# A change to a kernel

A Trainium2 kernel in raw Bass. Each change is traced through the code before it is run; then its result is given, and at the end why.

## The inputs

From the reference program:

~~~python
kernel_name = 'mk_seq_preln_d1_jaxref_r4_95ad8f'
~~~

The reference program's inputs, by name, type and shape:

~~~text
L0_attn_hidden_states: float32 [1, 2048, 512]
L0_attn_Wq: float32 [512, 512]
L0_attn_Wk: float32 [512, 512]
L0_attn_Wv: float32 [512, 512]
L0_attn_Wb: float32 [512, 8]
L0_attn_conv_q: float32 [512, 4]
L0_attn_conv_k: float32 [512, 4]
L0_attn_conv_v: float32 [512, 4]
L0_attn_norm_w: float32 [64]
L0_attn_Wo: float32 [512, 512]
L0_ffn_gate_w: float32 [16, 512]
L0_ffn_expert_up_w: float32 [16, 704, 512]
L0_ffn_expert_down_w: float32 [16, 512, 352]
L0_ffn_shared_up_w: float32 [1408, 512]
L0_ffn_shared_down_w: float32 [512, 704]
~~~

## The kernel

This version passes the check below. Parts that the changes do not touch are left out, as marked.

~~~python
from contextlib import ExitStack
import concourse.bass as bass
from concourse import mybir
F32 = mybir.dt.float32
I32 = mybir.dt.int32
ALU = mybir.AluOpType
ACT = mybir.ActivationFunctionType
AX = mybir.AxisListType
P = 128
T, D = 2048, 512
H, DH = 8, 64
NT = T // P
DC = D // P
HH = H // 2
TAPS = 4
HALO = TAPS - 1
LEVELS = 6
E = 16
LN_EPS, L2_EPS, RMS_EPS = 1e-5, 1e-6, 1e-5
I = 352
IC = [P, P, I - 2 * P]
UPW = DC * 2 * I
DNW = len(IC) * D
B = 32
# ... lines 25 to 35 left out
        self.v, self.par = v, par
def wait_tile(eng, sem, tile, per_tile=1, k=None):
    k = per_tile if k is None else k
    eng.wait_ge(sem, tile.v * per_tile + k)
def wait_before(eng, sem, tile, per_tile=1, back=1):
    if isinstance(tile.v, int) and tile.v < back:
        return
    eng.wait_ge(sem, (tile.v - (back - 1)) * per_tile)
class Chain:
    def __init__(self, eng, sem, per_tile):
        self.eng, self.sem, self.n, self.k = eng, sem, per_tile, 0
    def begin(self, tile):
        assert self.k in (0, self.n), (self.k, self.n)
        self.tile, self.k = tile, 0
        self.started = not (isinstance(tile.v, int) and tile.v == 0)
    def done(self, ins):
        ins.then_inc(self.sem, 1)
        self.k += 1
        return self.k
    def wait(self, k=None):
# ... lines 56 to 61 stand in the diff
    step(a(0), b(1), None, None)
    step(b(1), a(2), a(0), None)
    step(a(2), b(3), b(1), a(0))
    step(b(3), a(4), a(2), b(1))
    with eng.Fori(4, NT - 2, 2) as i:
        step(a(i), b(i + 1), b(i - 1), a(i - 2))
        step(b(i + 1), a(i + 2), a(i), b(i - 1))
    step(a(NT - 2), b(NT - 1), b(NT - 3), a(NT - 4))
# ... lines 70 to 76 stand in the diff
        return es.enter_context(nc.semaphore(name))
    ident = sb("ident", [P, P])
    causal = sb("causal", [P, P])
    xor_i, xor_j = sb("xor_i", [P, P], I32), sb("xor_j", [P, P], I32)
    scratch = sb("scratch", [P, 5, P])
    dist, dist_lo, dist_up, ge_a, ge_b = (scratch[:, i] for i in range(5))
    zeros = scratch[:, 0:D // P].rearrange("p c n -> p (c n)")
# ... lines 84 to 88 left out
    w3 = sb("w3", [P, 3, DC, D])
    wb = sb("wb", [P, DC, H])
    cw = sb("cw", [P, 3 * DC, TAPS])
    nw = sb("nw", [P, 1])
    wo = sb("wo", [P, DC, D])
    gw = sb("gw", [P, DC, E])
# ... lines 95 to 102 left out
    tok = sb("tok", [P, 2, D])
    sq = sb("sq", [P, 2, D])
    ss, rqk = sb("ss", [P, 2 * H]), sb("rqk", [P, 2 * H])
    qn = sb("qn", [P, D])
    kn = [sb(f"kn{i}", [P, D]) for i in range(2)]
    nkb = sb("nkb", [P, D])
    vb = [sb(f"vb{i}", [P, D]) for i in range(2)]
    QT, KT, KBT = ([sb(f"{n}{i}", [P, DC, P]) for i in range(2)] for n in ("QT", "KT", "KBT"))
    TiT, PT = ([sb(f"{n}{i}", [P, HH, P]) for i in range(2)] for n in ("TiT", "PT"))
    AB, A5 = ([sb(f"{n}{i}", [P, HH, P]) for i in range(2)] for n in ("AB", "A5"))
    A6 = [sb(f"A6_{i}", [DH, HH, DH]) for i in range(2)]
# ... lines 114 to 123 stand in the diff
    x2n = sb("x2n", [P, D])
    x2g = sb("x2g", [P, DC, P])
    x2r = [sb(f"x2r{i}", [P, D]) for i in range(2)]
    wsh = sb("wsh", [P, UPW + DNW])
    ssg, sa = sb("ssg_t", [P, len(IC), P]), sb("sa_t", [P, len(IC), P])
    def bank(name):
# ... lines 130 to 135 stand in the diff
        "shared_w_loaded", "sh_gate_psum", "sh_silu", "sh_up_psum", "sh_gated", "sh_down_psum", "sh_added"))
    s_st2 = [sem(f"acc_stored{i}") for i in range(2)]
    (s_xload, s_wload, s_wo, s_iota, s_const, s_masks, s_wos, s_S0,
     s_stats, s_r1, s_xn, s_xTp, s_xnT, s_proj, s_raw, s_conv, s_sil, s_bp, s_th, s_beta, s_nbeta,
     s_tokp, s_tok, s_sq, s_vb, s_ss, s_rqk, s_knorm, s_back, s_qkT,
     s_D1, s_AT, s_T0, s_PT, s_Y, s_Ys, s_Z, s_T, s_Rp, s_R, s_Up, s_U, s_Op, s_O, s_Sp, s_S,
     s_so, s_ro, s_on, s_oTp, s_oT, s_yp, s_x2, s_r2, s_x2n, s_x2Tp, s_x2nT, s_lgp, s_lg,
     c_dF, c_dD, c_dB, c_aF, c_init) = (sem(n) for n in (
# ... lines 144 to 166 left out
    def over_heads(ap):
        return ap.unsqueeze(2).to_broadcast([P, H, DH])
    def by_half(buf, hf):
        return buf[:, :].rearrange("p (n f d) -> p f n d", f=2, d=DH)[:, hf]
    def settle(eng):
        eng.nop(nofuse=True)
        eng.wait_ge(s_const, 5)
    def over_mats(ap):
        return ap.unsqueeze(1).to_broadcast([P, HH, P])
    def over_stack(ap):
        return ap.unsqueeze(1).to_broadcast([P, HH, B])
    with nc.Block() as block:
# ... lines 179 to 202 stand in the diff
            for i in range(4):
                sp.dma_start(rows[:, R4 * i:R4 * (i + 1), :], zeros.unsqueeze(1).to_broadcast([P, R4, D]))\
                  .then_inc(s_zeroed, 16)
            sp.wait_ge(s_zeroed, 16 * 4)
            av = acc_d.rearrange("(t p) d -> t p d", p=P)
            def step(t, nxt, prev, old):
                if old:
                    wait_tile(sp, s_hacc, old)
                    sp.dma_start(av[old.v], x2r[old.par][:, :]).then_inc(s_st2[old.par], 16)
            run_tiles(sp, step)
            for par in range(2):
                sp.wait_ge(s_st2[par], 16 * NT // 2)
        @block.gpsimd
        def _(pool):
# ... lines 217 to 250 left out
            def o_rnorm(t):
                wait_tile(pool, s_so, t)
                wait_before(pool, s_on, t)
# ... lines 254 to 258 left out
            def t64_blocks(t, hf):
# ... lines 260 to 262 left out
                for b in range(2):
                    rows = slice(B * b, B * b + B)
                    pool.tensor_copy(T64[hf][rows, :, B * b:B * b + B], Tst[hf][rows, :, :]).then_inc(s_T64, 1)
# ... lines 266 to 281 left out
        def _(act):
# ... lines 283 to 314 left out
            def back_copy(t, i):
# ... lines 316 to 318 left out
                act.activation(dst[:, :, :], mats(pF[i % 2][:, :]), ACT.Copy,
                               scale=DH ** -0.5 if i == 0 else 1.0).then_inc(s_qkT, 1)
            def ab_copy(t, hf):
# ... lines 322 to 324 left out
                for b in range(BLOCKS):
                    rows = slice(B * b, B * b + B)
                    act.activation(AB[hf][rows, :, rows], mats(pZ[hf][rows, :])[:, :, rows], ACT.Copy).then_inc(s_AB, 1)
            def a56_copy(t, hf):
                wait_before(act, s_Z, t, 2 * LEVELS)
                for b in (0, 2):
                    rows, cols = slice(B * b, B * b + B), slice(B * b + B, B * b + 2 * B)
                    act.activation(A5[hf][rows, :, cols], mats(pZ[hf][rows, :])[:, :, cols], ACT.Copy).then_inc(s_AT, 1)
                act.activation(A6[hf][:, :, :], mats(pZ[hf][0:DH, :])[:, :, DH:P], ACT.Copy).then_inc(s_AT, 1)
            def y_copy(t, k, hf):
# ... lines 335 to 341 left out
                elif k == 5:
                    for b in (1, 3):
                        rows, cols = slice(B * b, B * b + B), slice(B * (b - 1), B * b)
                        act.activation(Y5[hf][rows, :, cols], stack(pY[hf][rows, :]), ACT.Copy).then_inc(s_Ys, 1)
                else:
                    act.activation(Y6[hf][DH:P, :, :], mats(pY[hf][DH:P, :])[:, :, 0:DH], ACT.Copy)\
                       .then_inc(s_Ys, 1)
            def u_copy(t):
                wait_tile(act, s_Up, t)
                wait_before(act, s_Sp, t)
                act.activation(U[:, :, :, :], pZT[0][:, :].rearrange("p (f n d) -> p f n d", f=2, d=DH), ACT.Copy)\
# ... lines 353 to 359 stand in the diff
                    act.activation(by_half(osq, hf), o, ACT.Square).then_inc(s_O, 1)
            def oT_copy(t):
                wait_tile(act, s_oTp, t)
                wait_before(act, s_yp, t)
# ... lines 364 to 369 left out
            def keep_x2n(t):
                wait_tile(act, s_x2n, t)
                act.activation(xall[:, t.v, :], x2n[:, :], ACT.Copy).then_inc(s_xkeep, 1)
            def shared_silu(t):
                wait_tile(act, s_hg, t)
                wait_before(act, s_ha, t)
                act.activation(ssg[:, :, :], mats(pZ[0][:, 0:len(IC) * P]), ACT.Silu).then_inc(s_hs, 1)
# ... lines 377 to 420 left out
        def _(pe):
# ... lines 422 to 424 left out
                for c in range(DC):
                    mm = pe.transpose(pF[0][:, c * P:(c + 1) * P], xn[:, c * P:(c + 1) * P], ident[:, :])
                mm.then_inc(s_xTp, 1)
# ... lines 428 to 433 stand in the diff
                    wait_tile(pe, s_xnT, t)
                for c in range(DC):
                    for k in range(DC):
                        mm = pe.matmul(pF[(i + 1) % 2][:, c * P:(c + 1) * P], w3[:, i, k, c * P:(c + 1) * P],
                                       xnT[:, k, :], start=(k == 0), stop=(k == DC - 1))
# ... lines 439 to 444 stand in the diff
                mm.then_inc(s_bp, 1)
            def to_tokens(t, i):
                wait_tile(pe, s_sil, t, 3, i + 1)
# ... lines 448 to 468 left out
            def gram(t, hf):
# ... lines 470 to 474 left out
                for n in range(HH):
                    rows, cols = slice(DH * hf, DH * hf + DH), slice(n * P, (n + 1) * P)
# ... lines 477 to 527 left out
            def state_out(t):
# ... lines 529 to 533 left out
                for hf in range(2):
                    rows = slice(DH * hf, DH * hf + DH)
# ... lines 536 to 547 left out
            def outputs(t, old):
# ... lines 549 to 551 left out
                for hf in range(2):
                    rows = slice(DH * hf, DH * hf + DH)
# ... lines 554 to 558 left out
                for hf in range(2):
                    rows = slice(DH * hf, DH * hf + DH)
# ... lines 561 to 565 left out
            def oT_turn(t, nxt):
                wait_tile(pe, s_on, t)
# ... lines 568 to 572 left out
                mm.then_inc(s_oTp, 1)
            def out_proj(t, nxt):
                wait_tile(pe, s_oT, t)
                if isinstance(t.v, int) and t.v == 0:
                    pe.wait_ge(s_wos, DC)
# ... lines 578 to 583 left out
                mm.then_inc(s_yp, 1)
# ... lines 585 to 599 left out
            def shared_up(t, part):
                if isinstance(t.v, int) and t.v == 0:
                    pe.wait_ge(s_wsh, 3 * 16)
                for c in range(len(IC)):
                    for k in range(DC):
                        lo = 2 * I * k + I * part + P * c
                        mm = pe.matmul(pZ[part][:, c * P:(c + 1) * P], wsh[:, lo:lo + P], x2g[:, k, :],
                                       start=(k == 0), stop=(k == DC - 1))
                mm.then_inc((s_hg, s_hu)[part], 1)
# ... lines 609 to 620 left out
            def shared_down(t, newer):
                wait_tile(pe, s_ha, t)
                if newer:
                    wait_tile(pe, s_x2nT, newer)
                for c in range(len(IC)):
# ... lines 626 to 632 stand in the diff
                if t:
                    gram(t, 0)
                    gram(t, 1)
                    stack_a(t, 0)
# ... lines 637 to 699 left out
        def _(dve):
# ... lines 701 to 709 left out
            for b in range(BLOCKS):
                rows = slice(B * b, B * b + B)
                dve.tensor_copy(dist_st[rows, :], dist_lo[rows, rows]).then_inc(c_init, 1)
                dve.tensor_copy(ident_st[rows, :], ident[rows, rows]).then_inc(c_init, 1)
# ... lines 714 to 724 left out
                    n += 1
            dve.wait_ge(c_init, n)
            dve.memset(zeros, 0.0).then_inc(s_zero, 1)
# ... lines 728 to 737 stand in the diff
                    dve.wait_ge(s_xload, 16 if t.v == 0 else 4 * 16)
                fr.wait(0)
                wait_before(dve, s_xn, t)
                settle(dve)
                a = fr.done(dve.bn_stats(st1[:, :], xall[:, t.v, :]))
                fr.wait(a)
                settle(dve)
                b = fr.done(dve.bn_aggr(mv1[:, :], st1[:, :]))
                fr.wait(b)
                wait_before(dve, s_r1, t)
                dve.tensor_scalar(ve1[:, :], mv1[:, 1:2], LN_EPS, None, ALU.add).then_inc(s_stats, 1)
# ... lines 749 to 753 left out
            def conv(t, i, half):
# ... lines 755 to 762 left out
                for j in range(TAPS - 1):
                    for c in cs:
                        fr.wait(last[c])
                        ins = dve.scalar_tensor_tensor(out=acc[:, c, :], in0=raw[:, c, j:j + P],
# ... lines 767 to 772 left out
            def betas(t):
# ... lines 774 to 778 left out
                dve.tensor_scalar(beta[:, :], th[:, :], 0.5, 0.5, ALU.mult, ALU.add).then_inc(s_beta, 1)
# ... lines 780 to 812 left out
            def update_t(t, k, hf):
# ... lines 814 to 828 left out
                elif k == 5:
                    wait_tile(dve, s_T64, t, 2 * 2, 2 * (hf + 1))
                    dve.tensor_copy(T64[hf][B:2 * B, :, 0:B], stack(pZT[hf][B:2 * B, :])).then_inc(s_T, 1)
                    for g in range(2):
                        rows = slice(DH * g, DH * g + B)
# ... lines 834 to 836 left out
                else:
                    dve.tensor_copy(TiT[hf][0:DH, :, DH:P], mats(pZT[hf][0:DH, :])[:, :, DH:P]).then_inc(s_T, 1)
# ... lines 839 to 845 left out
            def update_s(t):
# ... lines 847 to 850 left out
                dve.tensor_tensor(S[:, :], S[:, :], pZT[1][:, 0:HH * DH], ALU.add).then_inc(s_S, 1)
            def o_sums(t):
# ... lines 853 to 857 left out
                dve.tensor_scalar(so[:, :], so[:, :], 1.0 / DH, RMS_EPS, ALU.mult, ALU.add).then_inc(s_so, 1)
            def make_on(t):
                wait_tile(dve, s_ro, t)
                wait_before(dve, s_oTp, t)
                dve.tensor_tensor(heads(on[:, :]), heads(osb[:, :]), over_heads(ro[:, :]), ALU.mult).then_inc(s_on, 1)
            def make_x2(t):
                wait_tile(dve, s_yp, t)
                if not (isinstance(t.v, int) and t.v < 2):
                    dve.wait_ge(s_st2[t.par], (t.v - t.par) * 8)
                dve.tensor_tensor(x2r[t.par][:, :], xall[:, t.v, :], pF[0][:, :], ALU.add).then_inc(s_x2, 1)
# ... lines 868 to 876 left out
                dve.tensor_scalar(ve2[:, :], mv2[:, 1:2], LN_EPS, None, ALU.add).then_inc(s_x2, 1)
# ... lines 878 to 883 left out
            def shared_gated(t):
# ... lines 885 to 887 left out
                dve.tensor_tensor(sa[:, :, :], ssg[:, :, :], mats(pZ[1][:, 0:len(IC) * P]), ALU.mult).then_inc(s_ha, 1)
            def shared_add(t):
                wait_tile(dve, s_hd, t)
                dve.tensor_tensor(x2r[t.par][:, :], x2r[t.par][:, :], pF[0][:, :], ALU.add).then_inc(s_hacc, 1)
            def logits(t):
                wait_tile(dve, s_lgp, t)
                dve.tensor_copy(lg[:, t.v, :], pF[1][:, 0:E]).then_inc(s_lg, 1)
            def step(t, nxt, prev, old):
                if nxt:
# ... lines 897 to 902 stand in the diff
                if nxt:
                    make_xn(nxt)
                if prev:
# ... lines 906 to 932 left out
                    shared_add(old)
                if t:
                    update_s(t)
# ... lines 936 to 943 stand in the diff
        return es.enter_context(nc.sbuf_tensor(name, shape, dt))
    mx, sm = sb("mx", [P, NT]), sb("sm", [P, NT])
    z, sc = sb("z", [P, NT, E]), sb("sc", [P, NT, E])
    gs, grank, gsel = (sb(n, [P, NT, G]) for n in ("gs", "grank", "gsel"))
    rank, cmp_, sel = sb("rank", [P, NT, E]), sb("cmp", [P, NT, E]), sb("sel", [P, NT, E])
    before, ones = sb("before", [P, P]), sb("ones", [P, P])
    cnt, seg, inc = sb("cnt", [P, E, NT]), sb("seg", [P, E, NT]), sb("inc", [P, E, NT])
    nti = sb("nti", [P, E], I32)
    nt, one_e, tinc, posf = sb("nt", [P, E]), sb("one_e", [P, E]), sb("tinc", [P, E]), sb("posf", [P, NT, E])
    pj = sb("pj", [P, NT, K])
    qi, qc = sb("qi", [1, NQ]), sb("qc", [1, NQ, E])
    qf, q3 = sb("qf", [1, NQ]), sb("q3", [1, NQ])
    pre = es.enter_context(nc.psum_tensor("pre", [P, NT * E], F32))
    tot = es.enter_context(nc.psum_tensor("tot", [P, NT * E], F32))
    s_z, s_e, s_d, s_k, s_sel, s_cnt = (es.enter_context(nc.semaphore(n)) for n in (
# ... lines 959 to 961 left out
    with nc.Block() as block:
# ... lines 963 to 983 left out
        def _(dve):
            n = [0]
            def link(ins):
                ins.then_inc(s_d, 1)
                n[0] += 1
                dve.wait_ge(s_d, n[0])
            def ranks(dst, v, count):
                link(dve.memset(dst, 0.0))
                for j in range(count):
                    one = v[:, :, j:j + 1]
                    tmp = cmp_[:, :, 0:count]
                    ins = dve.tensor_tensor(tmp[:, :, 0:j + 1], one.to_broadcast([P, NT, j + 1]),
                                            v[:, :, 0:j + 1], ALU.is_gt)
                    if j + 1 < count:
                        ins.then_inc(s_d, 1)
                        n[0] += 1
                        ins = dve.tensor_tensor(tmp[:, :, j + 1:], one.to_broadcast([P, NT, count - 1 - j]),
# ... lines 1001 to 1004 left out
            dve.tensor_tensor(z[:, :, :], lg[:, :, :], over(mx[:, :], E), ALU.subtract).then_inc(s_z, 1)
# ... lines 1006 to 1019 left out
            dve.tensor_scalar(sel[:, :, :], rank[:, :, :], float(K), None, ALU.is_lt).then_inc(s_sel, 1)
# ... lines 1021 to 1038 left out
            link(dve.scalar_tensor_tensor(out=cnt[:, :, :], in0=nt[:, :].unsqueeze(2).to_broadcast([P, E, NT]),
                                          scalar=float(P), in1=cnt[:, :, :], op0=ALU.mult, op1=ALU.add))
            link(dve.tensor_tensor(posf[:, :, :], pre[:, :].rearrange("p (t e) -> p t e", e=E),
                                   cnt[:, :, :].rearrange("p e t -> p t e"), ALU.add))
            for j in range(K):
                link(dve.tensor_scalar(sel[:, :, :], rank[:, :, :], float(j), None, ALU.is_equal))
                link(dve.tensor_tensor(cmp_[:, :, :], sel[:, :, :], posf[:, :, :], ALU.mult))
                link(dve.tensor_reduce(pj[:, :, j], cmp_[:, :, :], AX.X, ALU.add))
                link(dve.tensor_tensor(cmp_[:, :, :], sel[:, :, :], sc[:, :, :], ALU.mult))
                link(dve.tensor_reduce(wsel[:, :, j], cmp_[:, :, :], AX.X, ALU.add))
            link(dve.tensor_copy(pos[:, :, :], pj[:, :, :]))
            dve.wait_ge(s_k, 4)
            link(dve.tensor_tensor(qc[:, :, :], qi[:, :].unsqueeze(2).to_broadcast([1, NQ, E]),
                                   tinc[0:1, :].unsqueeze(1).to_broadcast([1, NQ, E]), ALU.is_ge))
# ... lines 1053 to 1065 stand in the diff
    def sb(name, shape, dt=F32):
        return es.enter_context(nc.sbuf_tensor(name, shape, dt))
    def sem(name):
        return es.enter_context(nc.semaphore(name))
    w = sb("w", [P, NS, UPW + DNW])
    ident = sb("ident2", [P, P])
    acc = sb("acc_all", [P, NT, D])
    gath = [sb(f"gath{i}", [P, K, D]) for i in range(2)]
    xg = [sb(f"xg{i}", [P, DC, N]) for i in range(2)]
    ssg = [sb(f"ssg{i}", [P, N]) for i in range(2)]
    sa = [sb(f"sa{i}", [P, len(IC), N]) for i in range(2)]
    xs = [sb(f"xs{i}", [P, D]) for i in range(2)]
# ... lines 1078 to 1081 left out
    def bank(n):
        return es.enter_context(nc.psum_tensor(n, [P, N], F32))
# ... lines 1084 to 1086 left out
    s_w, s_accl, s_id = sem("weights_loaded"), sem("acc_loaded"), sem("ident_ready")
    s_xgp, s_xg = sem("group_turned_psum"), sem("group_turned")
    s_scat = sem("rows_scattered")
    s_xl, s_ys = [sem(f"slots_loaded{i}") for i in range(2)], [sem(f"slots_stored{i}") for i in range(2)]
    s_xTp, s_xT, s_gp, s_g, s_up, s_a, s_aTp, s_aT, s_yp, s_y = (sem(n) for n in (
        "slotsT_psum", "slotsT_ready", "gate_psum", "gate_silu", "up_psum", "gated_ready", "gatedT_psum",
        "gatedT_ready", "y_psum2", "y_ready"))
    s_sup, s_ssg, s_sa, s_sdn, s_sacc = (sem(n) for n in (
        "shared_up_psum", "shared_silu", "shared_gated", "shared_down_psum", "shared_added"))
    s_gath = [sem(f"rows_gathered{i}") for i in range(2)]
# ... lines 1097 to 1115 stand in the diff
        return isinstance(q, int) and q >= NQ - 1
    def end(q):
        return isinstance(q, int) and q == NQ
    def wait_pos(eng, s, value):
        if not (isinstance(value, int) and value <= 0):
            eng.wait_ge(s, value)
    with nc.Block() as block:
        @block.sync
        def _(sp):
            xv = xs_d.rearrange("(q p) d -> q p d", p=P)
            yv = ys_d.rearrange("(q p) d -> q p d", p=P)
            for i in range(NG):
# ... lines 1128 to 1133 stand in the diff
            def body(q, par):
                if not (isinstance(q, int) and q >= NQ - 2):
                    sp.wait_ge(s_xTp, q + 1)
                    sp.dma_start(xs[par][:, :], xv[q + 2]).then_inc(s_xl[par], 16)
                if not first(q):
                    sp.wait_ge(s_y, q)
                    sp.dma_start(yv[q - 1], y[1 - par][:, :]).then_inc(s_ys[1 - par], 16)
            run_slots(sp, body)
            ov = out.rearrange("b (t p) d -> p (b t) d", p=P)
            for i in range(0, NT, 2):
                sp.wait_ge(s_comb, i + 2)
                sp.dma_start(ov[:, i:i + 2, :], acc[:, i:i + 2, :]).then_inc(s_out, 16)
# ... lines 1146 to 1159 stand in the diff
                               base=0, pattern=[[-1, P]], channel_multiplier=1).then_inc(s_id, 1)
            for i in range(NT):
# ... lines 1162 to 1183 stand in the diff
                for j in range(K):
                    pool.indirect_dma_start(out=gath[i % 2][:, j, :], out_offset=None, in_=ys_d[:, :],
                                            in_offset=bass.IndirectOffsetOnAxis(ap=pos[:, i, j:j + 1], axis=0))\
                        .then_inc(s_gath[i % 2], 16)
        @block.scalar
        def _(act):
            def shared(groups):
                for gr in groups:
                    for i in range(TPG):
                        act.wait_ge(s_xgp, TPG * gr + i + 1)
                        if gr >= 2:
                            act.wait_ge(s_sup, len(IC) * (gr - 1))
                        act.activation(xg[gr % 2][:, :, P * i:P * i + P],
                                       pD[i][:, :].rearrange("p (c n) -> p c n", c=DC), ACT.Copy).then_inc(s_xg, 1)
                    for c in range(len(IC)):
                        u, m = len(IC) * gr + c, IC[c]
                        wait_pos(act, s_sa, u - 1)
                        act.wait_ge(s_sup, u + 1)
                        act.activation(ssg[u % 2][0:m, :], pG[u % 2][0:m, :], ACT.Silu).then_inc(s_ssg, 1)
# ... lines 1203 to 1207 left out
            def body(q, par):
                if first(q):
                    turned_rows(0, 0)
                if not first(q):
                    act.wait_ge(s_aTp, q)
                    wait_pos(act, s_yp, q - 1)
                    act.activation(aT[:, 0:2, :], pA[:, 0:2 * P].rearrange("p (c n) -> p c n", c=2), ACT.Copy)\
                       .then_inc(s_aT, 1)
                    act.activation(aT[0:IC[2], 2, :], pA[0:IC[2], 2 * P:3 * P], ACT.Copy).then_inc(s_aT, 1)
                if not last(q):
                    turned_rows(q + 1, 1 - par)
                if not end(q):
                    act.wait_ge(s_gp, q + 1)
                    wait_pos(act, s_a, q)
                    act.activation(g[:, :], pG[0][:, 0:I], ACT.Silu).then_inc(s_g, 1)
                if not first(q):
                    act.wait_ge(s_yp, q)
                    if not (isinstance(q, int) and q < 3):
                        act.wait_ge(s_ys[1 - par], (q - 1 - (1 - par)) * 8)
                    act.activation(y[1 - par][:, :], pYq[:, :], ACT.Copy).then_inc(s_y, 1)
# ... lines 1228 to 1231 left out
        def _(dve):
            comb = [0]
            def gated(gr, c):
                u, m = len(IC) * gr + c, IC[c]
                if c == 0:
                    wait_pos(dve, s_sdn, TPG * (gr - 1))
# ... lines 1238 to 1240 left out
            def accumulate(gr, i):
                j = TPG * gr + i
                dve.wait_ge(s_sdn, j + 1)
                dve.wait_ge(s_accl, 16 * (gr + 1))
                dve.tensor_tensor(acc[:, j, :], acc[:, j, :], pD[i][:, :], ALU.add).then_inc(s_sacc, 1)
            def combine(i):
                dve.wait_ge(s_gath[i % 2], 16 * K * (i // 2 + 1))
                dve.wait_ge(s_sacc, i + 1)
                for j in range(K):
                    ins = dve.scalar_tensor_tensor(out=acc[:, i, :], in0=gath[i % 2][:, j, :],
# ... lines 1251 to 1258 left out
            def shared(groups):
                combined = 0
                for gr in groups:
                    for c in range(len(IC)):
                        gated(gr, c)
                        if groups is tail:
                            combine(combined)
                            combined += 1
                for gr in groups:
                    for i in range(TPG):
                        accumulate(gr, i)
                        if groups is tail:
                            combine(combined)
                            combined += 1
                if groups is tail:
                    for i in range(combined, NT):
                        combine(i)
            def body(q, par):
                if not end(q):
                    dve.wait_ge(s_g, q + 1)
                    dve.wait_ge(s_up, q + 1)
                    wait_pos(dve, s_aTp, q)
                    dve.tensor_tensor(a[:, :], g[:, :], pU[0][:, 0:I], ALU.mult).then_inc(s_a, 1)
            shared(front)
            run_slots(dve, body)
# ... lines 1284 to 1290 stand in the diff
                        if gr == tail[0]:
                            pe.wait_ge(s_sacc, DNF)
                        for c in range(DC):
                            mm = pe.transpose(pD[i][:, c * P:(c + 1) * P], xall[:, TPG * gr + i, c * P:(c + 1) * P],
                                              ident[:, :])
                        mm.then_inc(s_xgp, 1)
                def up(gr):
                    pe.wait_ge(s_xg, TPG * (gr + 1))
                    for c in range(3):
                        u, m = 3 * gr + c, IC[c]
# ... lines 1301 to 1307 stand in the diff
                    pe.wait_ge(s_sa, 3 * (gr + 1))
                    for i in range(TPG):
                        pe.wait_ge(s_xg, TPG * groups[-1] + i + 1)
                        wait_pos(pe, s_sacc, TPG * (gr - 1) + i + 1)
# ... lines 1312 to 1318 stand in the diff
                    up(gr)
                for gr in groups:
                    down(gr)
            def turn_rows(q, par):
                pe.wait_ge(s_xl[par], (q - par) * 8 + 16)
                wait_pos(pe, s_xT, q)
                for c in range(DC):
                    mm = pe.transpose(pX[:, c * P:(c + 1) * P], xs[par][:, c * P:(c + 1) * P], ident[:, :])
                mm.then_inc(s_xTp, 1)
            def body(q, par):
                if first(q):
                    turn_rows(0, 0)
                if not end(q):
                    slot = pe.value_load(qslot[0:1, bass.ds(q, 1)], min_val=0, max_val=NS - 1)
                    expert = pe.value_load(qexp[0:1, bass.ds(q, 1)], min_val=0, max_val=E - 1)
                if not first(q):
                    before = pe.value_load(qslot[0:1, bass.ds(q - 1, 1)], min_val=0, max_val=NS - 1)
                    down = w[:, bass.ds(before, 1), :]
                    pe.wait_ge(s_a, q)
                    wait_pos(pe, s_aT, 2 * (q - 1))
                    for c in range(3):
                        mm = pe.transpose(pA[0:IC[c], c * P:(c + 1) * P], a[:, P * c:P * c + IC[c]], ident[:, :])
                    mm.then_inc(s_aTp, 1)
                if not last(q):
# ... lines 1343 to 1349 stand in the diff
                                       start=(k == 0), stop=(k == DC - 1))
                    mm.then_inc(s_gp, 1)
                if not first(q):
                    pe.wait_ge(s_aT, 2 * q)
                    wait_pos(pe, s_y, q - 1)
                    for c in range(3):
                        m = IC[c]
                        mm = pe.matmul(pYq[:, :], aT[0:m, c, :], down[0:m, :, UPW + D * c:UPW + D * (c + 1)],
                                       start=(c == 0), stop=(c == 2))
                    mm.then_inc(s_yp, 1)
                if not end(q):
                    wait_pos(pe, s_a, q)
                    for k in range(DC):
                        mm = pe.matmul(pU[0][:, 0:I], xsT[par][:, k, :],
# ... lines 1364 to 1377 stand in the diff
        lg = es.enter_context(nc.sbuf_tensor("lg", [P, NT, E], F32))
        wsel = es.enter_context(nc.sbuf_tensor("wsel", [P, NT, K], F32))
        pos = es.enter_context(nc.sbuf_tensor("pos", [P, NT, K], I32))
        qslot = es.enter_context(nc.sbuf_tensor("qslot", [1, NQ], I32))
# ... lines 1382 to 1395 stand in the diff
    import numpy as np
    import concourse.bacc as bacc
    from concourse.bass_utils import run_bass_kernel_spmd
    nc = bacc.Bacc("TRN2", target_bir_lowering=False, num_devices=1)
    laid = {n: np.asarray(inputs[n]) for n in _INS}
    laid['gate_T'] = np.asarray(inputs['L0_ffn_gate_w']).T
    up, down = np.asarray(inputs['L0_ffn_expert_up_w']), np.asarray(inputs['L0_ffn_expert_down_w'])
    sup, sdown = np.asarray(inputs['L0_ffn_shared_up_w']), np.asarray(inputs['L0_ffn_shared_down_w'])
    halves = sup.reshape(2, 2, I, D).transpose(1, 0, 2, 3).reshape(2, 2 * I, D)
    laid['up_T'] = np.concatenate([up, halves]).transpose(0, 2, 1)
    laid['down_T'] = np.concatenate([down.transpose(0, 2, 1), sdown.T.reshape(2, I, D)])
# ... lines 1407 to 1415 left out
~~~

## The check

Each version is built for the chip and then run in the instruction-level simulator with its race detector on. The run must end, and the outputs must be finite and agree with the reference within bounds. A version can fail by a data race, a semaphore race, a deadlock, NaN or inf, wrong values, a read of memory that it has not written, or a refusal by the build. The simulator fills memory that was never written with NaN and refuses most reads of bytes that still belong to an earlier tile.

## Change 1, to the kernel above

~~~diff
--- before.py
+++ after.py
@@ -56,6 +56,12 @@
         k = self.k if k is None else k
         if k or self.started:
             self.eng.wait_ge(self.sem, self.tile.v * self.n + k)
+def load_expert(eng, buf, up, down, loaded):
+    eng.dma_start(buf[:, 0:UPW].rearrange("p (c n) -> p c n", c=DC),
+                  up.rearrange("(c p) n -> p c n", p=P)).then_inc(loaded, 16)
+    eng.dma_start(buf[:, UPW:UPW + 2 * D].rearrange("p (c n) -> p c n", c=2),
+                  down[0:2 * P, :].rearrange("(c p) n -> p c n", p=P)).then_inc(loaded, 16)
+    eng.dma_start(buf[0:IC[2], UPW + 2 * D:UPW + DNW], down[2 * P:I, :]).then_inc(loaded, 16)
 def run_tiles(eng, step):
     a, b = (lambda v: Tile(v, 0)), (lambda v: Tile(v, 1))
     step(None, a(0), None, None)
@@ -70,7 +76,8 @@
     step(b(NT - 1), None, a(NT - 2), b(NT - 3))
     step(None, None, b(NT - 1), a(NT - 2))
     step(None, None, None, b(NT - 1))
-def attention(nc, es, x_d, wq_d, wk_d, wv_d, wb_d, cq_d, ck_d, cv_d, nw_d, wo_d, gw_d, wup_d, wdn_d, xall, lg, acc_d, xs_d):
+def attention(nc, es, x_d, wq_d, wk_d, wv_d, wb_d, cq_d, ck_d, cv_d, nw_d, wo_d, gw_d, wup_d, wdn_d, xall, lg, acc_d, xs_d,
+              wsh1, s_wsh1):
     def sb(name, shape, dt=F32):
         return es.enter_context(nc.sbuf_tensor(name, shape, dt))
     def sem(name):
@@ -114,10 +121,11 @@
     Tst, Yst, ZTs = ([sb(f"{n}{i}", [P, HH, B]) for i in range(2)] for n in ("Tst", "Yst", "ZTs"))
     Y5 = [sb(f"Y5_{i}", [P, HH, P]) for i in range(2)]
     Y6 = [sb(f"Y6_{i}", [P, HH, DH]) for i in range(2)]
-    T64 = [sb(f"T64_{i}", [DH, HH, DH]) for i in range(2)]
+    T64 = [buf[0:DH] for buf in Y6]
     S = sb("S", [P, HH * DH])
     R, U = sb("R", [P, 2, HH, DH]), sb("U", [P, 2, HH, DH])
-    osb, osq, on = sb("osb", [P, D]), sb("osq", [P, D]), sb("on", [P, D])
+    osb, osq = sb("osb", [P, D]), sb("osq", [P, D])
+    on = osb
     so, ro = sb("so", [P, H]), sb("ro", [P, H])
     oT = sb("oT", [P, DC, P])
     st2, mv2, r2, ve2 = sb("st2", [P, 6]), sb("mv2", [P, 2]), sb("r2", [P, 1]), sb("ve2", [P, 1])
@@ -130,6 +138,7 @@
         return es.enter_context(nc.psum_tensor(name, [P, D], F32))
     pY, pZ, pZT = ([bank(f"{n}{i}") for i in range(2)] for n in ("pY", "pZ", "pZT"))
     pF = [bank(f"pF{i}") for i in range(2)]
+    s_proj_w = [sem(f"proj_w_loaded{i}") for i in range(3)]
     s_AB, s_st, s_T64, s_clear = sem("AB_ready"), sem("A_stack_psum"), sem("T64_ready"), sem("cleared")
     s_zero, s_zeroed, s_xkeep = sem("zeros_ready"), sem("slots_zeroed"), sem("x2n_kept")
     s_wsh, s_hg, s_hs, s_hu, s_ha, s_hd, s_hacc = (sem(n) for n in (
@@ -179,24 +188,20 @@
         @block.sync
         def _(sp):
             xv = x_d.rearrange("b (t p) d -> p (b t) d", p=P)
-            for g in range(4):
-                sp.dma_start(xall[:, 4 * g:4 * g + 4, :], xv[:, 4 * g:4 * g + 4, :]).then_inc(s_xload, 16)
-                if g == 0:
-                    for i, w in enumerate((wq_d, wk_d, wv_d)):
-                        sp.dma_start(w3[:, i], w.rearrange("(c p) n -> p c n", p=P)).then_inc(s_wload, 16)
-                    sp.dma_start(wb[:, :, :], wb_d.rearrange("(c p) n -> p c n", p=P)).then_inc(s_wload, 16)
-                    for i, w in enumerate((cq_d, ck_d, cv_d)):
-                        sp.dma_start(cw[:, DC * i:DC * i + DC, :], w.rearrange("(c p) n -> p c n", p=P))\
-                          .then_inc(s_wload, 16)
+            sp.dma_start(xall[:, 0:1, :], xv[:, 0:1, :]).then_inc(s_xload, 16)
+            for i, w in enumerate((wq_d, wk_d, wv_d)):
+                sp.dma_start(w3[:, i], w.rearrange("(c p) n -> p c n", p=P)).then_inc(s_proj_w[i], 16)
+            sp.dma_start(wb[:, :, :], wb_d.rearrange("(c p) n -> p c n", p=P)).then_inc(s_wload, 16)
+            for i, w in enumerate((cq_d, ck_d, cv_d)):
+                sp.dma_start(cw[:, DC * i:DC * i + DC, :], w.rearrange("(c p) n -> p c n", p=P)).then_inc(s_wload, 16)
+            for lo, hi in ((1, 4), (4, 8), (8, NT)):
+                sp.dma_start(xall[:, lo:hi, :], xv[:, lo:hi, :]).then_inc(s_xload, 16)
             for i in range(2):
                 sp.dma_start(nw[DH * i:DH * i + DH, :], nw_d.rearrange("(p o) -> p o", o=1)).then_inc(s_wo, 16)
             sp.dma_start(wo[:, :, :], wo_d.rearrange("(c p) n -> p c n", p=P)).then_inc(s_wo, 16)
             sp.dma_start(gw[:, :, :], gw_d.rearrange("(c p) n -> p c n", p=P)).then_inc(s_wo, 16)
-            sp.dma_start(wsh[:, 0:UPW].rearrange("p (c n) -> p c n", c=DC),
-                         wup_d[E].rearrange("(c p) n -> p c n", p=P)).then_inc(s_wsh, 16)
-            sp.dma_start(wsh[:, UPW:UPW + 2 * D].rearrange("p (c n) -> p c n", c=2),
-                         wdn_d[E, 0:2 * P, :].rearrange("(c p) n -> p c n", p=P)).then_inc(s_wsh, 16)
-            sp.dma_start(wsh[0:IC[2], UPW + 2 * D:UPW + DNW], wdn_d[E, 2 * P:I, :]).then_inc(s_wsh, 16)
+            load_expert(sp, wsh, wup_d[E], wdn_d[E], s_wsh)
+            load_expert(sp, wsh1, wup_d[E + 1], wdn_d[E + 1], s_wsh1)
             rows = xs_d.rearrange("(p r) d -> p r d", p=P)
             R4 = rows.shape[1] // 4
             sp.wait_ge(s_zero, 1)
@@ -353,7 +358,7 @@
                    .then_inc(s_U, 1)
             def o_copy(t):
                 wait_tile(act, s_Op, t)
-                wait_before(act, s_on, t)
+                wait_before(act, s_oTp, t)
                 for hf in range(2):
                     o = heads(pZ[hf][:, 0:HH * DH])
                     act.activation(by_half(osb, hf), o, ACT.Copy).then_inc(s_O, 1)
@@ -428,6 +433,8 @@
             def project(t, i):
                 if i == 0:
                     wait_tile(pe, s_xnT, t)
+                if isinstance(t.v, int) and t.v == 0:
+                    pe.wait_ge(s_proj_w[i], 16)
                 if i == 2:
                     wait_tile(pe, s_raw, t, 3, 1)
                 if i == 1:
@@ -439,6 +446,8 @@
                 mm.then_inc(s_proj, 1)
             def betas(t):
                 wait_tile(pe, s_raw, t, 3, 2)
+                if isinstance(t.v, int) and t.v == 0:
+                    pe.wait_ge(s_wload, 4 * 16)
                 for k in range(DC):
                     mm = pe.matmul(in_turn(pF[0][:, 0:P], H), xnT[:, k, :], repeated(wb[:, k, :], P // H),
                                    start=(k == 0), stop=(k == DC - 1))
@@ -626,7 +635,6 @@
                     mm = pe.matmul(pF[0][:, :], sa[0:IC[c], c, :], wsh[0:IC[c], UPW + D * c:UPW + D * (c + 1)],
                                    start=(c == 0), stop=(c == len(IC) - 1))
                 mm.then_inc(s_hd, 1)
-            pe.wait_ge(s_wload, 7 * 16)
             pe.wait_ge(s_const, 5)
             pe.wait_ge(s_clear, 2 * 4)
             def step(t, nxt, prev, old):
@@ -728,10 +736,7 @@
             for buf in (AB, A5, Y5, T64):
                 for hf in range(2):
                     dve.memset(buf[hf][:, :, :], 0.0).then_inc(s_clear, 1)
-            dve.wait_ge(s_wload, 7 * 16)
-            dve.wait_ge(s_wo, 4 * 16)
-            for c in range(DC):
-                dve.tensor_scalar(wo[:, c, :], wo[:, c, :], nw[:, 0:1], None, ALU.mult).then_inc(s_wos, 1)
+            dve.wait_ge(s_wload, 4 * 16)
             def ln1_stats(t):
                 fr.begin(t)
                 if isinstance(t.v, int) and t.v < 2:
@@ -897,6 +902,10 @@
                     ln1_stats(nxt)
                 if prev:
                     o_sums(prev)
+                if t and isinstance(t.v, int) and t.v == 0:
+                    dve.wait_ge(s_wo, 4 * 16)
+                    for c in range(DC):
+                        dve.tensor_scalar(wo[:, c, :], wo[:, c, :], nw[:, 0:1], None, ALU.mult).then_inc(s_wos, 1)
                 if t:
                     start_t(t, 0)
                     start_t(t, 1)
@@ -936,8 +945,8 @@
             run_tiles(dve, step)
 G, TOPG, K = 4, 2, 4
 NE = E + 2
-NQ = 80
-assert NQ == K * T // P + E
+NQ = K * T // P + E - 1
+assert NQ % 2 == 1
 NS = 3
 def routing(nc, es, lg, wsel, pos, qslot, qexp, tiles_to):
     def sb(name, shape, dt=F32):
@@ -1053,13 +1062,12 @@
             link(dve.tensor_reduce(qf[:, :], qc[:, :, :], AX.X, ALU.add))
             link(dve.tensor_scalar(qf[:, :], qf[:, :], float(E - 1), None, ALU.min))
             link(dve.tensor_copy(qexp[:, :], qf[:, :]))
-            link(dve.tensor_scalar(qf[:, :], qf[:, :], 1.0, None, ALU.add))
             link(dve.tensor_copy(q3[:, :], qf[:, :]))
-            for m in range(NS, NE, NS):
+            for m in range(NS, E, NS):
                 link(dve.tensor_scalar(qc[:, :, 0], qf[:, :], float(m), -float(NS), ALU.is_ge, ALU.mult))
                 link(dve.tensor_tensor(q3[:, :], q3[:, :], qc[:, :, 0], ALU.add))
             link(dve.tensor_copy(qslot[:, :], q3[:, :]))
-def experts(nc, es, wup_d, wdn_d, xs_d, ys_d, acc_d, xall, wsel, pos, qslot, qexp, tiles_to, out):
+def experts(nc, es, wup_d, wdn_d, xs_d, ys_d, acc_d, xall, wsel, pos, qslot, qexp, tiles_to, wsh1, s_wsh1, out):
     N = 512
     NG = T // N
     TPG = N // P
@@ -1097,19 +1105,20 @@
     s_comb, s_cch, s_out = sem("combined"), sem("combine_chain"), sem("out_stored")
     front, tail = range(0, NG // 2), range(NG // 2, NG)
     DNF = TPG * NG // 2
-    def wup(slot, k):
-        return w[:, slot, 2 * I * k:2 * I * (k + 1)]
-    def wdn(slot, c):
-        return w[:, slot, UPW + D * c:UPW + D * (c + 1)]
+    def wup(k):
+        return wsh1[:, 2 * I * k:2 * I * (k + 1)]
+    def wdn(c):
+        return wsh1[:, UPW + D * c:UPW + D * (c + 1)]
     def run_slots(eng, body):
         body(0, 0)
         body(1, 1)
-        with eng.Fori(1, NQ // 2 - 1) as pair:
+        with eng.Fori(1, (NQ - 3) // 2) as pair:
             body(2 * pair, 0)
             body(2 * pair + 1, 1)
-        body(NQ - 2, 0)
-        body(NQ - 1, 1)
-        body(NQ, 0)
+        body(NQ - 3, 0)
+        body(NQ - 2, 1)
+        body(NQ - 1, 0)
+        body(NQ, 1)
     def first(q):
         return isinstance(q, int) and q == 0
     def last(q):
@@ -1128,6 +1137,9 @@
                 sp.dma_start(acc[:, TPG * i:TPG * i + TPG, :], acc_d.rearrange("(t p) d -> p t d", p=P)
                              [:, TPG * i:TPG * i + TPG, :]).then_inc(s_accl, 16)
                 sp.wait_ge(s_accl, 16 * (i + 1))
+            for s in range(NS):
+                load_expert(sp, w[:, s], wup_d[s], wdn_d[s], s_w)
+                sp.wait_ge(s_w, 48 * (s + 1))
             sp.wait_ge(s_scat, 16 * NT * K)
             for q in range(2):
                 sp.dma_start(xs[q][:, :], xv[q]).then_inc(s_xl[q], 16)
@@ -1146,14 +1158,6 @@
             sp.wait_ge(s_out, 16 * NT // 2)
         @block.gpsimd
         def _(pool):
-            def load(s, expert):
-                b = s % NS
-                pool.dma_start(w[:, b, 0:UPW].rearrange("p (c n) -> p c n", c=DC),
-                               wup_d[expert].rearrange("(c p) n -> p c n", p=P)).then_inc(s_w, 16)
-                pool.dma_start(w[:, b, UPW:UPW + 2 * D].rearrange("p (c n) -> p c n", c=2),
-                               wdn_d[expert, 0:2 * P, :].rearrange("(c p) n -> p c n", p=P)).then_inc(s_w, 16)
-                pool.dma_start(w[0:IC[2], b, UPW + 2 * D:UPW + DNW], wdn_d[expert, 2 * P:I, :]).then_inc(s_w, 16)
-            load(0, E + 1)
             pool.memset(ident[:, :], 0.0).then_inc(s_id, 1)
             pool.wait_ge(s_id, 1)
             pool.affine_select(out=ident[:, :], in_=ident[:, :], compare_op=ALU.not_equal, fill=1.0,
@@ -1162,22 +1166,15 @@
                 for j in range(K):
                     pool.indirect_dma_start(out=xs_d[:, :], out_offset=bass.IndirectOffsetOnAxis(
                         ap=pos[:, i, j:j + 1], axis=0), in_=xall[:, i, :], in_offset=None).then_inc(s_scat, 16)
-                if i in (1, 3):
-                    s = (i + 1) // 2
-                    pool.wait_ge(s_w, 48 * s)
-                    load(s, s - 1)
-            for s in range(NS, NE):
+            for s in range(NS, E):
                 pool.wait_ge(s_w, 48 * s)
-                if s == NS:
-                    pool.wait_ge(s_sdn, DNF)
-                else:
-                    done = pool.value_load(tiles_to[0:1, s - NS - 1:s - NS], min_val=1, max_val=NQ)
-                    pool.wait_ge(s_yp, done)
-                    pool.nop(nofuse=True)
-                    pool.wait_ge(s_id, 2)
-                load(s, s - 1 if s <= E else E + 1)
+                done = pool.value_load(tiles_to[0:1, s - NS:s - NS + 1], min_val=1, max_val=NQ)
+                pool.wait_ge(s_yp, done)
+                pool.nop(nofuse=True)
+                pool.wait_ge(s_id, 2)
+                load_expert(pool, w[:, s % NS], wup_d[s], wdn_d[s], s_w)
             for par in range(2):
-                pool.wait_ge(s_ys[par], 16 * NQ // 2)
+                pool.wait_ge(s_ys[par], 16 * ((NQ + 1 - par) // 2))
             for i in range(NT):
                 if i >= 2:
                     pool.wait_ge(s_comb, i - 1)
@@ -1284,7 +1281,7 @@
             shared(tail)
         @block.tensor
         def _(pe):
-            def shared(groups, slot):
+            def shared(groups):
                 def turn(gr):
                     for i in range(TPG):
                         wait_pos(pe, s_xg, TPG * (gr - 1) + i + 1)
@@ -1301,7 +1298,7 @@
                         wait_pos(pe, s_sa, u - 1)
                         for p, off in ((pG[u % 2], 0), (pU[u % 2], I)):
                             for k in range(DC):
-                                mm = pe.matmul(p[0:m, :], wup(slot, k)[:, off + P * c:off + P * c + m],
+                                mm = pe.matmul(p[0:m, :], wup(k)[:, off + P * c:off + P * c + m],
                                                xg[gr % 2][:, k, :], start=(k == 0), stop=(k == DC - 1))
                         mm.then_inc(s_sup, 1)
                 def down(gr):
@@ -1312,7 +1309,7 @@
                         for c in range(3):
                             m = IC[c]
                             mm = pe.matmul(pD[i][:, :], sa[gr % 2][0:m, c, P * i:P * i + P],
-                                           wdn(slot, c)[0:m, :], start=(c == 0), stop=(c == 2))
+                                           wdn(c)[0:m, :], start=(c == 0), stop=(c == 2))
                         mm.then_inc(s_sdn, 1)
                 for gr in groups:
                     turn(gr)
@@ -1343,7 +1340,7 @@
                     turn_rows(q + 1, 1 - par)
                 if not end(q):
                     pe.wait_ge(s_xT, q + 1)
-                    pe.wait_ge(s_w, expert * 48 + 96)
+                    pe.wait_ge(s_w, expert * 48 + 48)
                     wait_pos(pe, s_g, q)
                     for k in range(DC):
                         mm = pe.matmul(pG[0][:, 0:I], xsT[par][:, k, :], w[:, bass.ds(slot, 1), 2 * I * k:2 * I * k + I],
@@ -1364,14 +1361,13 @@
                                        w[:, bass.ds(slot, 1), 2 * I * k + I:2 * I * (k + 1)],
                                        start=(k == 0), stop=(k == DC - 1))
                     mm.then_inc(s_up, 1)
-            pe.wait_ge(s_w, 48)
+            pe.wait_ge(s_wsh1, 48)
             pe.wait_ge(s_id, 2)
-            shared(front, 0)
+            shared(front)
             pe.wait_ge(s_sacc, DNF)
             run_slots(pe, body)
-            pe.wait_ge(s_w, 48 * NE)
             pe.wait_ge(s_y, NQ)
-            shared(tail, (NE - 1) % NS)
+            shared(tail)
 def program(nc, x, wq, wk, wv, wb, cq, ck, cv, nw, wo, gw, wup, wdn, out):
     with ExitStack() as es:
         xall = es.enter_context(nc.sbuf_tensor("xall", [P, NT, D], F32))
@@ -1382,14 +1378,16 @@
         qexp = es.enter_context(nc.sbuf_tensor("qexp", [1, NQ], I32))
         tiles_to = es.enter_context(nc.sbuf_tensor("tiles_to", [1, E], I32))
         xs_d = nc.dram_tensor("slot_rows", (NQ * P, D), F32, kind="Internal").ap()
+        wsh1 = es.enter_context(nc.sbuf_tensor("wsh1", [P, UPW + DNW], F32))
+        s_wsh1 = es.enter_context(nc.semaphore("shared_w1_loaded"))
         acc_d = nc.dram_tensor("partial_sums", (T, D), F32, kind="Internal").ap()
         ys_d = nc.dram_tensor("slot_results", (NQ * P, D), F32, kind="Internal").ap()
         with ExitStack() as inner:
-            attention(nc, inner, x, wq, wk, wv, wb, cq, ck, cv, nw, wo, gw, wup, wdn, xall, lg, acc_d, xs_d)
+            attention(nc, inner, x, wq, wk, wv, wb, cq, ck, cv, nw, wo, gw, wup, wdn, xall, lg, acc_d, xs_d, wsh1, s_wsh1)
         with ExitStack() as inner:
             routing(nc, inner, lg, wsel, pos, qslot, qexp, tiles_to)
         with ExitStack() as inner:
-            experts(nc, inner, wup, wdn, xs_d, ys_d, acc_d, xall, wsel, pos, qslot, qexp, tiles_to, out)
+            experts(nc, inner, wup, wdn, xs_d, ys_d, acc_d, xall, wsel, pos, qslot, qexp, tiles_to, wsh1, s_wsh1, out)
 _INS = ['L0_attn_hidden_states', 'L0_attn_Wq', 'L0_attn_Wk', 'L0_attn_Wv', 'L0_attn_Wb', 'L0_attn_conv_q',
         'L0_attn_conv_k', 'L0_attn_conv_v', 'L0_attn_norm_w', 'L0_attn_Wo']
 def kernel(**inputs):
~~~

### Trace

1. Hunks in diff order.
- `load_expert`: three DMAs, 48 counts on a given semaphore.
- `attention` gains `wsh1`, `s_wsh1`.
- `T64` becomes rows 0:64 of `Y6`; `on` becomes `osb`.
- New semaphores `s_proj_w[0..2]`.
- SP loads: `xall` split 1/3/4/8 tiles, weights on own semaphores, both shared halves loaded.
- `o_copy` waits `s_oTp`. PE `project` and `betas` get first-tile waits.
- The initial PE wait of 7*16 goes; DVE waits 4*16, and the `wo` scaling moves into step t=0.
- `NQ` goes from 80 to 79; `qslot` becomes expert mod 3.
- Experts: `wup`/`wdn` read `wsh1`; `run_slots` is for odd NQ; SP loads slots 0..2, Pool loads experts 3..15; the `s_ys` and `s_w` waits change.
- `program` allocates `wsh1` and its semaphore.

2. Projection loads. `w3[:, i]` is DMAed with `s_proj_w[i]` +16, and `project` waits `s_proj_w[i]` 16 at t=0. One DMA per semaphore, so 16 means landed. `wb` plus three `cw` give 4*16 on `s_wload`; PE `betas` and DVE both wait 64. Closed.

3. `s_xload`. Four DMAs give 64. Tile 0 waits 16 and tile 1 waits 64. Can 16 be reached with tile 0 missing? The Trainium skill's DMA page warns that DMAs sharing a semaphore in flight can fill a count early. Here the first is followed by seven weight DMAs, and then by three more on the same semaphore. The old text has the same sharing (four DMAs, first wait 16, seven DMAs between), so the change does not create it. Left as a small risk.

4. `T64`. Shape [64, HH, 64], from partition 0. Printed Y6 writes are `Y6[hf][DH:P, :, :]`, partitions 64..127; T64 writes are rows 0:64, so the bytes are disjoint. `dve.memset(buf[hf][:, :, :])` still gives 4*2=8 increments against `2 * 4`. PE's Y6 reads are left out; the old lower half was not written by any printed line. No fault shown.

5. `on = osb`. DVE multiplies `osb` by `ro` in place, element on element, with `s_ro` behind `s_so` behind the sums. Next writer is `o_copy(t)`, which overwrites `osb` once `s_oTp` of tile t-1 is in, meaning the PE turn has read it. At t=0 the wait is skipped. `osq` is covered because `s_oTp` follows `s_on`, which follows the sums. Could PE's `oT_turn(t-1)` stand behind something that needs `o_copy(t)`? The step order is left out, so this is not decided on the page.

6. `wo` scaling. At t=0, DVE waits `s_wo` 64 and makes DC increments of `s_wos`; PE `out_proj` at t=0 waits `s_wos` DC. Those DMAs depend on nothing in the step. Closed.

7. Is NQ = 79 enough? Worst tile sum is floor((8192 + 16*127)/128) = floor(79.875) = 79. Enough.

8. `run_slots`. Bodies 0, 1; Fori 1..37 gives q 2..75; then 76 (par 0), 77 (1), 78 (0), 79 (1). SP loads xv[q+2] for q up to 76, hence xv[78]. Stores: parity 0 has 40, parity 1 has 39; the waits are 16*40 and 16*39. ACT at q=79 waits (78-0)*8 = 624 = 39*16. Closed.

9. Slots. `q3` subtracts 3 for m = 3,6,9,12,15: e=15 gives 0, e=4 gives 1. Pool places s in `s % NS`, matching. PE waits e*48+48: 48 for e=0, 768 for e=15, and 16 loads make 768. SP waits 48, 96, 144 after each load and Pool starts s=3 with `s_w` 144, so increments stay ordered. Overwriting slot 0 with s=3 waits `s_yp` for tiles_to[0], the end of expert 0; s=15 uses index 12. When PE waits for expert e at tile q, `s_yp` is q-1, and tiles_to[e-3] is at most q-1 if e-1 or e-2 has a tile. The old indices gave the same relation. Closed for nonempty experts.

10. Shared weights. `s_wsh1` gets 48 and PE waits 48 before `shared(front)`; nothing rewrites `wsh1`, so the tail reads are good.

11. Space. `wsh1` is (2816+1536)*4 = 17408 B; the aliases return 4096 B, net 13312 B. In the attention scope several allocations are left out, so no total can be formed. In the experts scope the printed buffers plus `xall` and `wsh1` come to about 190 KiB before the left-out ones. A small build risk remains.

12. What else uses NQ? `xs_d` is (79*128, 512). In SP: `rows = xs_d.rearrange("(p r) d -> p r d", p=P)`, so `rows.shape[1]` = 79. `R4 = rows.shape[1] // 4` = 19. The loop `for i in range(4)` zeroes `rows[:, R4 * i:R4 * (i + 1), :]`: r 0..18, 19..37, 38..56, 57..75. With NQ=80, R4 was 20 and the four trips covered 0..79. Now r = 76, 77, 78 are skipped for every p: 3*128 = 384 DRAM rows, numbers 79p+76..79p+78.

13. Are the skipped rows written otherwise? The only other printed writer of `xs_d` is the scatter of NT*K*P = 8192 rows at `pos`. There are 10112 rows, so 1920 stay as padding. Skipped rows come in threes every 79 rows, so nearly every 128-row tile holds one or two groups. Padding is each expert's tail plus whole unused tiles at the end. Tile 78 covers rows 9984..10111 and holds 10030..10032 and 10109..10111; row 10111 could be scattered only if all 79 tiles were used and the last were full. The remaining padding would have to avoid every group as well, which is not credible.

14. Are they read? SP runs `sp.dma_start(xs[par][:, :], xv[q + 2])` for q up to 76, the full 128 rows of each tile from 2 to 78. PE then transposes all of `xs`. `s_zeroed` 64 and `s_scat` are both met, so nothing blocks: the load takes bytes never written, which the simulator holds as NaN. Final gathers only use real slots, so the output might even be clean if NaN stayed in its row, but the read itself occurs.

15. Forecast. The fault met on practically every schedule is the load of unzeroed padding rows of `xs_d`, caused by 79 // 4 = 19 leaving three rows per partition. It shows as a read of never-written memory, with NaN on the way as the other name for the same event. The lesser risks are space in attention and the unseen order around `s_oTp`.

Verdict before the run: it reads memory that it has not written, or goes out of bounds (chance of passing: 7 in 100).

### Result

The version produced NaN or inf.

~~~text
NonfiniteError: slot_rows has 3072 nan elements, 4.6875%
~~~

## Trying a fix

Step 12 names it: `R4 = rows.shape[1] // 4` leaves three rows per partition unzeroed. The message's 3072 elements are six rows of 512 among 128, as in tile 1: rows 155..157 and 234..236. The four zeroing DMAs must cover all 79 rows, keeping 64 counts.

~~~diff
--- before.py
+++ after.py
@@ -204,8 +204,9 @@
             load_expert(sp, wsh1, wup_d[E + 1], wdn_d[E + 1], s_wsh1)
             rows = xs_d.rearrange("(p r) d -> p r d", p=P)
-            R4 = rows.shape[1] // 4
+            nrows = rows.shape[1]
             sp.wait_ge(s_zero, 1)
             for i in range(4):
-                sp.dma_start(rows[:, R4 * i:R4 * (i + 1), :], zeros.unsqueeze(1).to_broadcast([P, R4, D]))\
+                lo, hi = nrows * i // 4, nrows * (i + 1) // 4
+                sp.dma_start(rows[:, lo:hi, :], zeros.unsqueeze(1).to_broadcast([P, hi - lo, D]))\
                   .then_inc(s_zeroed, 16)
             sp.wait_ge(s_zeroed, 16 * 4)
~~~

The bounds become 0, 19, 39, 59 and 79, so every row of `xs_d` is zeroed once by disjoint DMAs, and `s_zeroed` still reaches 64 before the scatter. No memory is added. The run already got as far as the slot loads, so the build and attention held. What remains unseen is the later part: the odd ending of `run_slots`, the expert reloads and the final gathers. Their printed counts agree for NQ = 79. Chance of passing: 90 in 100.

The patched version stopped with an error in the simulator.

~~~text
RuntimeError: Attempt to update semaphore #190 weights_loaded in software dma but it must start at 0 and instead its value is 144
~~~

### A second try, on top of the first

The first fault is gone: the NaN in `slot_rows` no longer appears, and a second fault that it hid now shows. A software DMA found `weights_loaded`, which is `s_w`, at 144 instead of 0. Change 1 moved the loads of slots 0..2 to SP, three DMAs of 16 each, so 3 * 48 = 144. Pool waits for `tiles_to[0]` tiles and then issues expert 3 through `load_expert(pool, ...)`, its first DMA on that semaphore. The Trainium skill's DMA page asks that a DMA semaphore be 0 at first DMA use. The repair must give `s_w` one issuing side. A second semaphore would make the wait on PE, `expert * 48 + 48`, negative or conditional for low experts. So Pool issues all sixteen loads, at the places that the passing version used.

~~~diff
--- before.py
+++ after.py
@@ -1139,7 +1139,4 @@
                              [:, TPG * i:TPG * i + TPG, :]).then_inc(s_accl, 16)
                 sp.wait_ge(s_accl, 16 * (i + 1))
-            for s in range(NS):
-                load_expert(sp, w[:, s], wup_d[s], wdn_d[s], s_w)
-                sp.wait_ge(s_w, 48 * (s + 1))
             sp.wait_ge(s_scat, 16 * NT * K)
             for q in range(2):
@@ -1160,4 +1157,5 @@
         @block.gpsimd
         def _(pool):
+            load_expert(pool, w[:, 0], wup_d[0], wdn_d[0], s_w)
             pool.memset(ident[:, :], 0.0).then_inc(s_id, 1)
             pool.wait_ge(s_id, 1)
@@ -1168,4 +1166,8 @@
                     pool.indirect_dma_start(out=xs_d[:, :], out_offset=bass.IndirectOffsetOnAxis(
                         ap=pos[:, i, j:j + 1], axis=0), in_=xall[:, i, :], in_offset=None).then_inc(s_scat, 16)
+                if i in (1, 3):
+                    s = (i + 1) // 2
+                    pool.wait_ge(s_w, 48 * s)
+                    load_expert(pool, w[:, s], wup_d[s], wdn_d[s], s_w)
             for s in range(NS, E):
                 pool.wait_ge(s_w, 48 * s)
~~~

`s_w` now starts at 0 under Pool and takes 48 per expert. Pool waits 48 and 96 before slots 1 and 2, and 144 before expert 3, so no two loads mix their counts, and PE still finds 768 at the end. The other semaphores printed with Pool DMAs, `s_scat` and `s_gath`, have Pool alone. The shared half stays in `wsh1`. The risk left is a fault in the later reloads or the tail, not yet reached by a run. Chance of passing: 86 in 100.

The patched version passed the check.

The pass confirms the two patches together: all rows of `xs_d` are zeroed, and `s_w` now has Pool as its one issuer. It does not test where the loads of experts 0 to 2 must stand among the scatters, and the patched version was not run on a chip. The patch cures both faults. It gives up one part of the change, SP's loads of slots 0 to 2, and keeps `wsh1` and NQ = 79.

## Why change 1 failed

The rule that decides the first fault is the check's: memory never written holds NaN. The passing kernel was protected because 80 divides by 4 without remainder. On a chip the rows would hold old bytes. Finite ones stay in padding rows that no real slot gathers; whether a NaN among them would do harm is unclear (not run).

The second fault has another rule. The Trainium skill's DMA page wants one dedicated semaphore for DMA, at 0 at its first DMA use, and the simulator refuses the run when the first software DMA on a semaphore finds another value. SP's first DMA on `s_w` did find 0, so it is the message that applies the rule to Pool's first one. Waiting for 144 orders the counts, but it does not bring the semaphore back to 0. Before the change Pool alone issued the loads on `s_w`, from its opening `load(0, E + 1)` onwards, so the semaphore stood at 0 there. What a chip does with SP's counts on it was not run.

The trace in hindsight. The trace reached the first fault, but the run names it NaN, which the trace gave only as "the other name for the same event". Step 12 decided it, and steps 13 and 14 carried it to the load.

It missed the second. Step 9 lists SP's and Pool's DMAs on `s_w` and closes them because "increments stay ordered"; the order holds, but Pool's first DMA needs the semaphore at 0.

Step 11 is false in "about 190 KiB": `xall`, `wsh1` and the printed experts buffers make 188928 B, 184.5 KiB, or about 186.7 KiB with `lg`, `wsel`, `pos` and the small tables.

Steps 4, 5 and 11 leaned on left-out lines. The patched version leaves the aliases and `wsh1` alone, so its pass settles the space and `s_oTp` doubts for the simulator. The shared `s_xload` of step 3 also stays, untested on a chip.

To carry over. When a change alters a tile count, divide it again in every loop that initialises the buffer by parts, and check that the parts reach the last row before whole tiles with padding are loaded. When it moves DMAs to another engine, check, besides the counts, that, for this simulator, their semaphore is at 0 at the first software DMA on it.
